# A change to a kernel

A Trainium2 kernel in Tile. Each change is traced through the code before it is run; then its result is given, and at the end why.

## The inputs

The reference program's inputs, by name, type and shape:

~~~text
x: float32 [4, 1024, 256]
ctx_1024: float32 [4, 77, 256]
itok_BxS2_4_31999: int32 [4, 77]
ctxb_2048x64: float32 [4, 77, 64]
mask_1x1xSxS2_if1: int32 [1, 1, 1024, 77]
mask_BxSxS2_bk0: bool [4, 1024, 77]
L0_xattn_A: float32 [64, 64]
L0_xattn_Bmat: float32 [256, 64]
L0_xattn_Cmat: float32 [64, 256]
L0_xattn_W_in: float32 [256, 256]
L0_xattn_b_in: float32 [256]
L0_xattn_W_qkv: float32 [768, 256]
L0_xattn_b_qkv: float32 [768]
L0_xattn_W_o: float32 [256, 256]
L0_xattn_b_o: float32 [256]
L0_xattn_W_prog: float32 [256, 64]
L0_xattn_b_prog: float32 [256]
L0_xattn_g1: float32 [256]
L0_xattn_beta1: float32 [256]
L0_xattn_g2: float32 [256]
L0_xattn_beta2: float32 [256]
L1_xattn_ln_g: float32 [256]
L1_xattn_ln_b: float32 [256]
L1_xattn_wq: float32 [256, 1024]
L1_xattn_bq: float32 [1024]
L1_xattn_wkv: float32 [256, 2048]
L1_xattn_bkv: float32 [2048]
L1_xattn_wo: float32 [1024, 256]
L1_xattn_bo: float32 [256]
L2_xattn_Wq: float32 [256, 256]
L2_xattn_bq: float32 [256]
L2_xattn_Wk: float32 [256, 256]
L2_xattn_bk: float32 [256]
L2_xattn_Wv: float32 [256, 256]
L2_xattn_bv: float32 [256]
L2_xattn_Wo: float32 [256, 256]
L2_xattn_bo: float32 [256]
L2_xattn_ln_g: float32 [256]
L2_xattn_ln_b: float32 [256]
L3_xattn_qn_w: float32 [256]
L3_xattn_qn_b: float32 [256]
L3_xattn_cn_w: float32 [256]
L3_xattn_cn_b: float32 [256]
L3_xattn_n2_w: float32 [256]
L3_xattn_n2_b: float32 [256]
L3_xattn_q_w: float32 [256, 256]
L3_xattn_kv_w: float32 [256, 512]
L3_xattn_proj_w: float32 [256, 256]
L3_xattn_proj_b: float32 [256]
L3_xattn_fc1_w: float32 [256, 1024]
L3_xattn_fc1_b: float32 [1024]
L3_xattn_fc2_w: float32 [1024, 256]
L3_xattn_fc2_b: float32 [256]
~~~

## The kernel

This version passes the check below.

~~~python
from contextlib import ExitStack
import concourse.bass as bass
import concourse.tile as tile
from concourse import mybir
from concourse.masks import make_identity
from concourse._compat import with_exitstack
F32 = mybir.dt.float32
FR = mybir.dt.float32r
BF = mybir.dt.bfloat16
I32 = mybir.dt.int32
U8 = mybir.dt.uint8
AF = mybir.ActivationFunctionType
ALU = mybir.AluOpType
AX = mybir.AxisListType
PSUM = bass.MemoryType.PSUM
DRAM = bass.MemoryType.DRAM
NB, T, D, NK = 4, 1024, 256, 77
EPS = 1e-5
SL = 16
SC = T // SL
SW = (SC + 1) * 2
ROUNDS = 6
NEG = -3.38e38
NT = 2
TB = NT * 128
WA, LA, WB, LB = 6, 2, 4, 10
NX, NE = 6, 4
NCH = 5
ROWS = [128, 128, 128, 128, 104]
def pieces(lo, hi):
    return list(range(lo // 128, (hi - 1) // 128 + 1))
def rounds_of(groups):
    out = []
    for i in range(max(len(g) for g in groups)):
        for j, g in enumerate(groups):
            if i < len(g):
                out.append((j, g[i], i == 0, i == len(g) - 1))
    return out
@with_exitstack
def body(ctx: ExitStack, tc: tile.TileContext, w, out, stop_after=None):
    nc = tc.nc
    pe, dve, act, pool, sp = nc.tensor, nc.vector, nc.scalar, nc.gpsimd, nc.sync
    def mk(p, shape, dt=F32, name="t", **kw):
        if name in SMALL and id(p) in BUFS:
            kw["bufs"] = 8
        elif "bufs" not in kw and name in BUFS.get(id(p), {}):
            kw["bufs"] = BUFS[id(p)][name]
        return p.tile(shape, dt, name=name, tag=kw.pop("tag", name), **kw)
    BUFS = {}
    SMALL = ("lnst", "lnmv", "lnrs", "rs_v", "rs_t", "rs_i", "mx", "sm", "r")
    psS = ctx.enter_context(tc.tile_pool(name="psS", bufs=2, space=PSUM))
    psT = ctx.enter_context(tc.tile_pool(name="psT", bufs=2, space=PSUM))
    psM = ctx.enter_context(tc.tile_pool(name="psM", bufs=2, space=PSUM))
    dr = ctx.enter_context(tc.tile_pool(name="dr", bufs=1, space=DRAM))
    cst = ctx.enter_context(tc.tile_pool(name="cst", bufs=1))
    rctx = ExitStack()
    scn = rctx.enter_context(tc.tile_pool(name="scn", bufs=1, side="right"))
    def bank():
        return psM.tile([128, 512], F32, name="pm", tag="pm")
    def tbank():
        return psT.tile([128, 512], F32, name="pt", tag="pt")
    def row(p, name):
        t = mk(p, [128, w[name].shape[0]], name="r_" + name)
        sp.dma_start(out=t, in_=w[name].partition_broadcast(128))
        return t
    def col(p, ap, n, name):
        t = mk(p, [128, n], name="c_" + name)
        sp.dma_start(out=t, in_=ap.rearrange("(c p) -> p c", p=128))
        return t
    def load_w(p, ap, name):
        c = ap.shape[0] // 128
        t = mk(p, [128, c, ap.shape[1]], name=name)
        sp.dma_start(out=t, in_=ap.rearrange("(c p) n -> p c n", p=128))
        return t
    def split(dst_hi, dst_lo, src):
        act.copy(dst_hi, src)
        dve.tensor_tensor(dst_lo, src, dst_hi, ALU.subtract)
    ident = mk(cst, [128, 128], name="ident")
    make_identity(nc, ident)
    identb = mk(cst, [128, 128], BF, name="identb")
    dve.tensor_copy(identb, ident)
    m8 = mk(cst, [128, 8], name="m8")
    dve.tensor_reduce(m8, ident.rearrange("p (h d) -> p h d", d=16), AX.X, ALU.add)
    m4 = mk(cst, [128, 4], name="m4")
    dve.tensor_reduce(m4, ident.rearrange("p (h d) -> p h d", d=32), AX.X, ALU.add)
    ones = mk(cst, [128, 128], name="ones")
    dve.memset(ones, 1.0)
    hm = mk(cst, [128, NCH, 8], name="hm")
    dve.memset(hm, 1.0)
    pool.affine_select(hm, hm, pattern=[[128, NCH], [-NK, 8]], base=0,
                       channel_multiplier=1, compare_op=ALU.is_ge, fill=0.0)
    pool.affine_select(hm, hm, pattern=[[-128, NCH], [NK, 8]], base=NK - 1,
                       channel_multiplier=-1, compare_op=ALU.is_ge, fill=0.0)
    causal = mk(cst, [128, NK], BF, name="causal")
    dve.memset(causal, 0.0)
    pool.affine_select(causal, causal, pattern=[[-1, NK]], base=0,
                       channel_multiplier=1, compare_op=ALU.is_ge, fill=NEG)
    def transpose_w(src, nchunk, dst, scale_col=None, k=1.0):
        for kc in range(2):
            for o in range(0, nchunk, 4):
                n = min(4, nchunk - o)
                ps = bank()
                for i in range(n):
                    pe.transpose(ps[:, i * 128:(i + 1) * 128],
                                 src[:, o + i, kc * 128:(kc + 1) * 128], ident)
                d = dst[:, kc, o * 128:(o + n) * 128]
                if scale_col is None and k == 1.0:
                    act.copy(d, ps[:, :n * 128])
                elif scale_col is None:
                    dve.tensor_scalar(d, ps[:, :n * 128], k, None, ALU.mult)
                else:
                    dve.tensor_scalar(d, ps[:, :n * 128], scale_col[:, kc:kc + 1], k,
                                      ALU.mult, ALU.mult)
    def col_times_w(wt, vec, n, out_t, k=1.0, add=None):
        ps = bank()
        for m in range(n):
            for kc in range(2):
                pe.matmul(ps[:, m:m + 1], lhsT=wt[:, kc, m * 128:(m + 1) * 128],
                          rhs=vec[:, kc:kc + 1], start=kc == 0, stop=kc == 1)
        if add is None:
            dve.tensor_scalar(out_t, ps[:, :n], k, None, ALU.mult)
        else:
            dve.tensor_tensor(out_t, ps[:, :n], add, ALU.add)
            if k != 1.0:
                dve.tensor_scalar(out_t, out_t, k, None, ALU.mult)
    def split_w(p, src, name):
        h = mk(p, list(src.shape), FR, name=name + "h")
        l = mk(p, list(src.shape), FR, name=name + "l")
        split(h, l, src)
        return h, l
    def mm3(o, a, b, start, stop):
        pe.matmul(o, lhsT=a[0], rhs=b[0], start=start, stop=False)
        pe.matmul(o, lhsT=a[0], rhs=b[1], start=False, stop=False)
        pe.matmul(o, lhsT=a[1], rhs=b[0], start=False, stop=stop)
    def rsqrt(p, y, var, n, rows):
        v = mk(p, [128, n], name="rs_v")[:rows]
        t = mk(p, [128, n], name="rs_t")[:rows]
        i = mk(p, [128, n], I32, name="rs_i")[:rows]
        dve.tensor_scalar(v, var, EPS, None, ALU.add)
        dve.tensor_scalar(i, v.bitcast(I32), 1, None, ALU.logical_shift_right)
        dve.tensor_scalar(y.bitcast(I32), i, -1.0, float(0x5F3759DF), ALU.mult, ALU.add)
        dve.tensor_scalar(v, v, -0.5, None, ALU.mult)
        for _ in range(3):
            dve.tensor_tensor(t, y, y, ALU.mult)
            dve.tensor_tensor(t, t, v, ALU.mult)
            dve.scalar_tensor_tensor(y, t, 1.5, y, ALU.add, ALU.mult)
    def ln_hat(p, src, n, rows=128, eng=None, name="xh"):
        st = mk(p, [128, n, 6], name="lnst")
        mv = mk(p, [128, n, 2], name="lnmv")
        rs = mk(p, [128, n], name="lnrs")
        xh = mk(p, [128, n, D], name=name)
        for i in range(n):
            dve.bn_stats(st[:rows, i], src[:rows, i])
            dve.bn_aggr(mv[:rows, i], st[:rows, i])
        rsqrt(p, rs[:rows], mv[:rows, :, 1], n, rows)
        for i in range(n):
            (eng or dve).tensor_scalar(xh[:rows, i], src[:rows, i], mv[:rows, i, 0:1],
                                       rs[:rows, i:i + 1], ALU.subtract, ALU.mult)
        return xh
    def to_T(xh):
        ps = bank()
        for kc in range(2):
            for i in range(NT):
                o = kc * TB + i * 128
                pe.transpose(ps[:, o:o + 128], xh[:, i, kc * 128:(kc + 1) * 128], ident)
        return ps.rearrange("p (c t) -> p c t", c=2)
    def to_T_split(p, xh, one=False):
        h = mk(p, [128, 2, TB], FR, name="xTh")
        l = mk(p, [128, 2, TB], FR, name="xTl")
        ps = to_T(xh)
        if one:
            act.activation(h, ps, AF.Identity, bias=ones[:, 0:1])
            dve.scalar_tensor_tensor(l, ps, 1.0, h, ALU.add, ALU.subtract)
        else:
            split(h, l, ps)
        return h, l
    def q_proj(p, wq, bq, xT):
        qh = mk(p, [128, 2, TB], FR, name="qTh")
        ql = mk(p, [128, 2, TB], FR, name="qTl")
        ps = bank().rearrange("p (m t) -> p m t", m=2)
        for m in range(2):
            sl = slice(m * 128, (m + 1) * 128)
            for kc in range(2):
                mm3(ps[:, m], (wq[0][:, kc, sl], wq[1][:, kc, sl]),
                    (xT[0][:, kc], xT[1][:, kc]), kc == 0, kc == 1)
        for m in range(2):
            act.activation(qh[:, m], ps[:, m], AF.Identity, bias=bq[:, m:m + 1])
            dve.scalar_tensor_tensor(ql[:, m], ps[:, m], bq[:, m:m + 1], qh[:, m], ALU.add, ALU.subtract)
        return qh, ql
    def stile():
        return psS.tile([128, 2, 512], F32, name="S", tag="S")
    def softmax_a(p, S, mult=None):
        sv = S[:, :, :308].rearrange("p j (h k) -> p j h k", k=NK)
        mx = mk(p, [128, 2, 4], name="mx")
        dve.tensor_reduce(mx, sv, AX.X, ALU.max)
        P = mk(p, [128, 8 * NK], name="P")
        pv = P.rearrange("p (j h k) -> p j h k", j=2, k=NK)
        dve.tensor_tensor(pv, sv, mx[:, :, :, None].broadcast_to([128, 2, 4, NK]), ALU.subtract)
        act.activation(P, P, AF.Exp)
        p8 = P.rearrange("p (h k) -> p h k", k=NK)
        if mult is not None:
            pool.tensor_tensor(p8, p8, mult[:, None, :].broadcast_to([128, 8, NK]), ALU.mult)
        return P
    def softmax_b(p, P, eps=None):
        p8 = P.rearrange("p (h k) -> p h k", k=NK)
        sm = mk(p, [128, 8], name="sm")
        dve.tensor_reduce(sm, p8, AX.X, ALU.add)
        if eps is not None:
            dve.tensor_scalar(sm, sm, eps, None, ALU.add)
        r = mk(p, [128, 8], name="r")
        dve.reciprocal(r, sm)
        pool.tensor_tensor(p8, p8, r[:, :, None].broadcast_to([128, 8, NK]), ALU.mult)
    def units(p, n, scores, done, eps=None, mult=None):
        P = {}
        for u in range(n + 2):
            if u >= 2:
                done(u - 2, P.pop(u - 2))
            if u < n:
                S = stile()
                scores(u, S)
                P[u] = softmax_a(p, S, mult(u) if mult else None)
            if 1 <= u <= n:
                softmax_b(p, P[u - 1], eps)
            if u < n + 1:
                yield
    def evac_T(eT, P, ti):
        for c0, n in ((0, 3), (3, 2)):
            tp = tbank()
            for c in range(c0, c0 + n):
                r = ROWS[c]
                pe.transpose(tp[:r, (c - c0) * 128:(c - c0) * 128 + 128], P[:, c * 128:c * 128 + r], ident)
            v = tp.rearrange("p (c t) -> p c t", t=128)
            if n == 3:
                act.copy(eT[:, c0:c0 + 3, ti * 128:(ti + 1) * 128], v[:, :3])
            else:
                act.copy(eT[:, 3, ti * 128:(ti + 1) * 128], v[:, 0])
                act.copy(eT[:104, 4, ti * 128:(ti + 1) * 128], v[:104, 1])
    def pv(ps, V, eT, off, groups):
        for g, c, st, en in rounds_of(groups):
            r = ROWS[c]
            o = off + g * 32
            pe.matmul(ps[32 * g:32 * g + 32, :], lhsT=V[:r, c, o:o + 32], rhs=eT[:r, c, :],
                      start=st, stop=en, tile_position=(0, 32 * g))
    def tokmm(ps, lhs, rhs, n):
        for t in range(NT):
            for c in range(n):
                pe.matmul(ps[:, t], lhsT=lhs(c, t), rhs=rhs(c), start=c == 0, stop=c == n - 1)
    def out_proj(oT, wo, xb, dst):
        ps = bank().rearrange("p (t d) -> p t d", d=D)
        tokmm(ps, lambda c, t: oT[:, c, t * 128:(t + 1) * 128], lambda c: wo[:, c], 2)
        dve.tensor_tensor(dst, ps, xb, ALU.add)
    def rowb(r):
        return r[:, None, :].broadcast_to([128, NT, D])
    def add_row(p, src, r, name="xb"):
        t = mk(p, [128, NT, D], name=name)
        pool.tensor_tensor(t, src, rowb(r), ALU.add)
        return t
    def toks(ap, b, i):
        return ap[b, i * TB:(i + 1) * TB].rearrange("(i p) d -> p i d", p=128)
    def drive(gens, width, lag):
        gens, live, n = list(gens), [], 0
        while gens or live:
            if gens and len(live) < width and n >= lag:
                live.append(gens.pop(0))
                n = 0
            n += 1
            for g in list(live):
                if next(g, 1) is not None:
                    live.remove(g)
            if not live:
                n = lag
    xcr = mk(scn, [128, 2, NB, NK], name="xcr")
    xch = mk(scn, [128, 2, NB, NK], name="xch")
    with tc.tile_pool(name="ctxp", bufs=2, side="right") as cp:
        for b in range(NB):
            ct = mk(cp, [128, 1, D], name="ct")
            sp.dma_start(out=ct[:NK, 0], in_=w["ctx_1024"][b])
            ch = ln_hat(cp, ct, 1, rows=NK, name="ch")
            ps = bank()
            for i, s in enumerate((ct, ch)):
                for kc in range(2):
                    o = (2 * i + kc) * 128
                    pe.transpose(ps[:, o:o + NK], s[:NK, 0, kc * 128:(kc + 1) * 128], ident[:NK, :NK])
            v = ps.rearrange("p (i c k) -> p i c k", i=2, k=128)
            act.copy(xcr[:, :, b], v[:, 0, :, :NK])
            dve.tensor_copy(xch[:, :, b], v[:, 1, :, :NK])
    def ctx_affine(p, g, b_):
        t = mk(p, [128, 2, NB, NK], name="cn")
        for kc in range(2):
            dve.tensor_scalar(t[:, kc], xch[:, kc], g[:, kc:kc + 1], b_[:, kc:kc + 1], ALU.mult, ALU.add)
        return t
    def k_blockdiag(p, cn, wk, bk, nh, mask, emit):
        pss = []
        for m in range(2):
            ps = bank()
            for kc in range(2):
                pe.matmul(ps[:, :NB * NK], lhsT=wk[:, kc, m * 128:(m + 1) * 128],
                          rhs=cn[:, kc].rearrange("p b k -> p (b k)"), start=kc == 0, stop=kc == 1)
            pss.append(ps)
        for b in range(NB):
            kf = mk(p, [128, 2, nh, NK], name="kf")
            for m in range(2):
                src = pss[m][:, b * NK:(b + 1) * NK][:, None, :].broadcast_to([128, nh, NK])
                mb = mask[:, :, None].broadcast_to([128, nh, NK])
                if bk is None:
                    dve.tensor_tensor(kf[:, m], src, mb, ALU.mult)
                else:
                    dve.scalar_tensor_tensor(kf[:, m], src, bk[:, m:m + 1], mb, ALU.add, ALU.mult)
            emit(b, kf.rearrange("p m h k -> p m (h k)"))
    def v_packed(p, cn, wv, voff, brow, dh, emit):
        nh = D // dh
        for b in range(NB):
            per = mk(p, [128, 2, 3, NK], name="per")
            pool.tensor_copy(per, cn[:, :, b][:, :, None, :].broadcast_to([128, 2, 3, NK]))
            pf = per.rearrange("p c r k -> p c (r k)")
            vp = mk(p, [128, NCH, D], name="vp")
            for c in range(NCH):
                o = (128 * c) % NK
                ps = bank()
                for kc in range(2):
                    pe.matmul(ps[:, :D], lhsT=pf[:, kc, o:o + 128], rhs=wv[:, kc, voff:voff + D],
                              start=kc == 0, stop=kc == 1)
                src = ps[:, :D]
                if brow is not None:
                    dve.tensor_tensor(vp[:, c], src, brow, ALU.add)
                    src = vp[:, c]
                g = nh // 8
                dve.tensor_tensor(vp[:, c].rearrange("p (g h d) -> p g h d", g=g, h=8),
                                  src.rearrange("p (g h d) -> p g h d", g=g, h=8),
                                  hm[:, c][:, None, :, None].broadcast_to([128, g, 8, dh]), ALU.mult)
            emit(b, vp)
    x1m_d = dr.tile([NB, T, D], F32, name="x1m_d")
    s_d = dr.tile([NB, 64, T], F32, name="s_d")
    Ut = mk(scn, [128, SL, SW], name="Ut")
    Z = mk(scn, [128, SL, SW], name="Z")
    AT = mk(cst, [128, 128], name="AT")
    A2 = mk(cst, [128, 128], name="A2")
    dve.memset(A2, 0.0)
    sp.dma_start(out=A2[0:64, 0:64], in_=w["L0_xattn_A"])
    sp.dma_start(out=A2[64:128, 64:128], in_=w["L0_xattn_A"])
    ps = bank()
    pe.transpose(ps[:, :128], A2, ident)
    act.copy(AT, ps[:, :128])
    dve.memset(Ut[:, SL - 1, 0:2], 0.0)
    dve.memset(Z[:, SL - 1, :], 0.0)
    with tc.tile_pool(name="wA", bufs=1, side="right") as wa, tc.tile_pool(name="bA", bufs=1, side="right") as ba:
        g1 = col(wa, w["L0_xattn_g1"], 2, "g1")
        be1 = col(wa, w["L0_xattn_beta1"], 2, "be1")
        g2 = col(wa, w["L0_xattn_g2"], 2, "g2")
        be2 = col(wa, w["L0_xattn_beta2"], 2, "be2")
        bqkv = col(wa, w["L0_xattn_b_qkv"], 6, "bqkv")
        bin_c = col(wa, w["L0_xattn_b_in"], 2, "bin")
        KA, VA = [None] * NB, [None] * NB
        woT = mk(wa, [128, 2, D], name="woT")
        wqT = mk(wa, [128, 2, D], name="wqT")
        bq = mk(wa, [128, 2], name="bq")
        wu = mk(wa, [128, 2, 64], name="wu")
        bu = mk(wa, [128, 1], name="bu")
        bo = row(wa, "L0_xattn_b_o")
        modr = mk(wa, [128, NB, D], name="modr")
        sc = 32 ** -0.5
        with tc.tile_pool(name="pA", bufs=1, side="right") as pa, tc.tile_pool(name="pA2", bufs=2, side="right") as pa2:
            wqkv = load_w(pa, w["L0_xattn_W_qkv"], "wqkv")
            wo = load_w(pa, w["L0_xattn_W_o"], "wo")
            win = load_w(pa, w["L0_xattn_W_in"], "win")
            bmat = load_w(pa, w["L0_xattn_Bmat"], "bmat")
            wprog = load_w(pa, w["L0_xattn_W_prog"], "wprog")
            wT = mk(pa, [128, 2, 768], name="wT")
            transpose_w(wqkv, 6, wT)
            transpose_w(wo, 2, woT)
            for kc in range(2):
                dve.tensor_scalar(wqT[:, kc], wT[:, kc, 0:D], g1[:, kc:kc + 1], sc, ALU.mult, ALU.mult)
            col_times_w(wT, be1, 2, bq, k=sc, add=bqkv[:, 0:2])
            wqA = split_w(wa, wqT, "wqA")
            vb = mk(pa, [128, 2, 128], name="vb")
            dve.tensor_copy(vb, bqkv[:, 4:6, None].broadcast_to([128, 2, 128]))
            ps = bank()
            for kc in range(2):
                pe.matmul(ps[:, :D], lhsT=vb[:, kc], rhs=woT[:, kc], start=kc == 0, stop=kc == 1)
            dve.tensor_tensor(bo, ps[:, :D], bo, ALU.add)
            bu_ps = bank()
            wu_raw = mk(pa, [128, 2, 64], name="wu_raw")
            ps = bank()
            for m in range(2):
                for kc in range(2):
                    pe.matmul(ps[:, m * 64:(m + 1) * 64], lhsT=win[:, kc, m * 128:(m + 1) * 128],
                              rhs=bmat[:, kc], start=kc == 0, stop=kc == 1)
            act.copy(wu_raw, ps[:, :128].rearrange("p (m s) -> p m s", s=64))
            for kc in range(2):
                dve.tensor_scalar(wu[:, kc], wu_raw[:, kc], g2[:, kc:kc + 1], None, ALU.mult)
            for q in (slice(0, 64), slice(64, 128)):
                for kc in range(2):
                    pe.matmul(bu_ps[q, 0:1], lhsT=bmat[:, kc], rhs=bin_c[:, kc:kc + 1], start=kc == 0, stop=False)
                for kc in range(2):
                    pe.matmul(bu_ps[q, 0:1], lhsT=wu_raw[:, kc], rhs=be2[:, kc:kc + 1], start=False, stop=kc == 1)
            act.copy(bu, bu_ps[:, 0:1])
            wpT = mk(pa, [64, D], name="wpT")
            ps = bank()
            for kc in range(2):
                pe.transpose(ps[:64, kc * 128:(kc + 1) * 128], wprog[:, kc], ident)
            act.copy(wpT, ps[:64, :D])
            bprog = row(pa, "L0_xattn_b_prog")
            for b in range(NB):
                cb = mk(pa2, [NK, 64], name="cb")
                sp.dma_start(out=cb, in_=w["ctxb_2048x64"][b])
                ps = bank()
                pe.matmul(ps[:64, 0:1], lhsT=cb, rhs=ones[:NK, 0:1], start=True, stop=True)
                pm = mk(pa2, [64, 128], name="pm_")
                dve.tensor_scalar(pm, ps[:64, 0:1].broadcast_to([64, 128]), 1.0 / NK, None, ALU.mult)
                ps = bank()
                pe.matmul(ps[:, :D], lhsT=pm, rhs=wpT, start=True, stop=True)
                dve.tensor_tensor(modr[:, b], ps[:, :D], bprog, ALU.add)
            cn0 = ctx_affine(pa, g1, be1)
            def emitK0(b, kf):
                h = mk(ba, [128, 2, 4 * NK], FR, name=f"KAh{b}")
                l = mk(ba, [128, 2, 4 * NK], FR, name=f"KAl{b}")
                split(h, l, kf)
                KA[b] = (h, l)
            def emitV0(b, vp):
                VA[b] = vp
            k_blockdiag(pa2, cn0, wT[:, :, D:2 * D], bqkv[:, 2:4], 4, m4, emitK0)
            v_pool = ba
            for b in range(NB):
                pass
            class _P:
                def __init__(self):
                    self.i = 0
                def tile(self, shape, dt, name, tag, **kw):
                    if tag == "vp":
                        self.i += 1
                        return ba.tile(shape, dt, name=f"vpA{self.i}", tag=f"vpA{self.i}")
                    return pa2.tile(shape, dt, name=name, tag=tag, **kw)
            v_packed(_P(), cn0, wT, 2 * D, None, 32, emitV0)
        with tc.tile_pool(name="kA", bufs=2, side="right") as k2:
            BUFS[id(k2)] = dict(xb=6, xh=4, xTh=3, xTl=3, qTh=3, qTl=3, P=6, x1=4, x2T=3, x1m=3, oT=3)
            def stream0(b, i):
                x4 = mk(k2, [128, NT, D], name="x4", bufs=6)
                sp.dma_start(out=x4, in_=toks(w["x"], b, i))
                xb = add_row(k2, x4, bo)
                xh = ln_hat(k2, x4, NT)
                yield
                xT = to_T_split(k2, xh)
                yield
                qT = q_proj(k2, wqA, bq, xT)
                yield
                eT = mk(k2, [128, NCH, TB], name="eT", bufs=3)
                def scores(u, S):
                    tk = slice(u * 128, (u + 1) * 128)
                    for j in range(2):
                        mm3(S[:, j, :308], (qT[0][:, j, tk], qT[1][:, j, tk]),
                            (KA[b][0][:, j], KA[b][1][:, j]), True, True)
                yield from units(k2, NT, scores, lambda u, P: evac_T(eT, P, u))
                yield
                oT = mk(k2, [128, 2, TB], name="oT")
                ps = bank().rearrange("p (u t) -> p u t", u=2)
                for u in range(2):
                    pv(ps[:, u], VA[b], eT, u * 128,
                       [pieces(NK * (4 * u + h), NK * (4 * u + h) + NK) for h in range(4)])
                act.copy(oT, ps)
                yield
                x1 = mk(k2, [128, NT, D], name="x1", bufs=3)
                out_proj(oT, woT, xb, x1)
                xh2 = ln_hat(k2, x1, NT)
                yield
                x2T = mk(k2, [128, 2, TB], name="x2T")
                act.copy(x2T, to_T(xh2))
                x1m = mk(k2, [128, NT, D], name="x1m")
                pool.tensor_tensor(x1m, x1, rowb(modr[:, b]), ALU.add)
                sp.dma_start(out=toks(x1m_d, b, i), in_=x1m)
                yield
                ph = slice(64 * (b // 2), 64 * (b // 2) + 64)
                ps = bank()
                for kc in range(2):
                    pe.matmul(ps[ph, :TB], lhsT=wu[:, kc], rhs=x2T[:, kc], start=kc == 0, stop=kc == 1)
                nch = TB // SL
                uv = Ut.rearrange("p j (c b) -> p b c j", b=2)[ph, b % 2, 1 + i * nch:1 + (i + 1) * nch, :]
                dve.tensor_scalar(uv, ps[ph, :TB].rearrange("p (c j) -> p c j", j=SL), bu[ph, 0:1], None, ALU.add)
            drive([stream0(b, i) for b in range(NB) for i in range(T // TB)], WA, LA)
    dG = dr.tile([NB, 128, 2, 2, 16 * NK], F32, name="dG")
    dVW = dr.tile([NB, 128, 10, D], F32, name="dVW")
    dK = [dr.tile([NB, 128, 2, 2, 8 * NK], F32, name=f"dK{l}") for l in (2, 3)]
    dV = [dr.tile([NB, 128, NCH, D], F32, name=f"dV{l}") for l in (2, 3)]
    csb = ctx.enter_context(tc.tile_pool(name="csb", bufs=1))
    wq2 = [mk(csb, [128, 2, D], FR, name=f"wq2{s}") for s in "hl"]
    wq3 = [mk(csb, [128, 2, D], FR, name=f"wq3{s}") for s in "hl"]
    f1 = [mk(csb, [128, 2, 1024], FR, name=f"f1{s}") for s in "hl"]
    wo2 = mk(csb, [128, 2, D], name="wo2")
    wo3 = load_w(csb, w["L3_xattn_proj_w"], "wo3")
    f2 = load_w(csb, w["L3_xattn_fc2_w"], "f2")
    bq2 = mk(csb, [128, 2], name="bq2")
    bq3 = mk(csb, [128, 2], name="bq3")
    bf1 = mk(csb, [128, 8], name="bf1")
    cmat = mk(csb, [64, D], name="cmat")
    sp.dma_start(out=cmat, in_=w["L0_xattn_Cmat"])
    bo1 = row(csb, "L1_xattn_bo")
    bo2 = row(csb, "L2_xattn_bo")
    g2r = row(csb, "L2_xattn_ln_g")
    b2r = row(csb, "L2_xattn_ln_b")
    bo3 = row(csb, "L3_xattn_proj_b")
    bf2 = row(csb, "L3_xattn_fc2_b")
    m2b = mk(csb, [128, 8, NK], BF, name="m2b")
    m2f = mk(csb, [128, 8, NK], name="m2f")
    def scan_round():
        for j in range(SL):
            ps = bank()
            pe.matmul(ps[:, :2 * SC], lhsT=AT, rhs=(Ut[:, SL - 1, 0:2 * SC] if j == 0 else Ut[:, j - 1, 2:SW]),
                      start=True, stop=False)
            pe.matmul(ps[:, :2 * SC], lhsT=AT, rhs=(Z[:, SL - 1, 0:2 * SC] if j == 0 else Z[:, j - 1, 2:SW]),
                      start=False, stop=True)
            act.activation(Z[:, j, 2:SW], ps[:, :2 * SC], AF.Silu)
    Sv = mk(scn, [128, (SC - 1) * 2], name="Sv")
    for r in range(ROUNDS):
        if r == ROUNDS - 1:
            dve.tensor_copy(Sv, Z[:, SL - 1, 2:2 * SC])
        scan_round()
    with tc.tile_pool(name="pB", bufs=1, side="right") as pb, tc.tile_pool(name="pB2", bufs=2, side="right") as pb2:
        mi = mk(pb, [128, 8, NK], I32, name="mi")
        sp.dma_start(out=mi, in_=w["mask_1x1xSxS2_if1"][0, 0].rearrange("(i p) k -> p i k", p=128))
        dve.tensor_copy(m2f, mi)
        dve.tensor_scalar(m2b, m2f, 0.0, -1e9, ALU.is_equal, ALU.mult)
        w2 = {}
        for n in ("Wq", "Wk", "Wv", "Wo"):
            t = mk(pb2, [128, 2, D], name="w2raw")
            sp.dma_start(out=t, in_=w["L2_xattn_" + n].rearrange("(c p) n -> p c n", p=128))
            w2[n] = wo2 if n == "Wo" else mk(pb, [128, 2, D], name="w2" + n)
            transpose_w(t, 2, w2[n], k=0.25 if n == "Wq" else 1.0)
        split(wq2[0], wq2[1], w2["Wq"])
        bqr = col(pb, w["L2_xattn_bq"], 2, "bq2r")
        dve.tensor_scalar(bq2, bqr, 0.25, None, ALU.mult)
        bk2 = col(pb, w["L2_xattn_bk"], 2, "bk2")
        bv2 = row(pb, "L2_xattn_bv")
        def emitK(l):
            def f(b, kf):
                h = mk(pb2, [128, 2, 2, 8 * NK], FR, name="kst")
                split(h[:, 0], h[:, 1], kf)
                sp.dma_start(out=dK[l][b], in_=h.bitcast(F32))
            return f
        def emitV(l):
            def f(b, vp):
                sp.dma_start(out=dV[l][b], in_=vp)
            return f
        k_blockdiag(pb2, xcr, w2["Wk"], bk2, 8, m8, emitK(0))
        v_packed(pb2, xcr, w2["Wv"], 0, bv2, 16, emitV(0))
        qn_w = col(pb, w["L3_xattn_qn_w"], 2, "qnw")
        qn_b = col(pb, w["L3_xattn_qn_b"], 2, "qnb")
        n2_w = col(pb, w["L3_xattn_n2_w"], 2, "n2w")
        n2_b = col(pb, w["L3_xattn_n2_b"], 2, "n2b")
        cnw = col(pb, w["L3_xattn_cn_w"], 2, "cnw")
        cnb = col(pb, w["L3_xattn_cn_b"], 2, "cnb")
        qw = load_w(pb, w["L3_xattn_q_w"], "qw")
        col_times_w(qw, qn_b, 2, bq3, k=0.25)
        for kc in range(2):
            dve.tensor_scalar(qw[:, kc], qw[:, kc], qn_w[:, kc:kc + 1], 0.25, ALU.mult, ALU.mult)
        split(wq3[0], wq3[1], qw)
        fw = load_w(pb, w["L3_xattn_fc1_w"], "fw")
        fb = col(pb, w["L3_xattn_fc1_b"], 8, "fb")
        col_times_w(fw, n2_b, 8, bf1, add=fb)
        for kc in range(2):
            dve.tensor_scalar(fw[:, kc], fw[:, kc], n2_w[:, kc:kc + 1], None, ALU.mult)
        split(f1[0], f1[1], fw)
        kvw = load_w(pb, w["L3_xattn_kv_w"], "kvw")
        cn3 = ctx_affine(pb2, cnw, cnb)
        k_blockdiag(pb2, cn3, kvw[:, :, 0:D], None, 8, m8, emitK(1))
        v_packed(pb2, cn3, kvw, D, None, 16, emitV(1))
    with tc.tile_pool(name="pC", bufs=1, side="right") as pb, tc.tile_pool(name="pC2", bufs=2, side="right") as pb2:
        lg = col(pb, w["L1_xattn_ln_g"], 2, "lg")
        lb = col(pb, w["L1_xattn_ln_b"], 2, "lb")
        lgr = row(pb, "L1_xattn_ln_g")
        lbr = row(pb, "L1_xattn_ln_b")
        dve.tensor_tensor(lbr, lbr, lgr, ALU.subtract)
        cn1 = ctx_affine(pb2, lg, lb)
        bqc = col(pb, w["L1_xattn_bq"], 8, "bq1")
        bkv = col(pb, w["L1_xattn_bkv"], 16, "bkv1")
        wq1 = load_w(pb, w["L1_xattn_wq"], "wq1")
        wq1T = mk(pb, [128, 8, D], name="wq1T")
        wtl = mk(pb, [128, 8], name="wtl")
        for m in range(8):
            ps = bank()
            for kc in range(2):
                pe.transpose(ps[:, kc * 128:(kc + 1) * 128], wq1[:, kc, m * 128:(m + 1) * 128], ident)
            tmp = mk(pb2, [128, D], name="wtmp")
            dve.tensor_tensor(tmp, ps[:, :D], lbr, ALU.mult)
            dve.tensor_reduce(wtl[:, m:m + 1], tmp, AX.X, ALU.add)
            dve.tensor_tensor(wq1T[:, m], ps[:, :D], lgr, ALU.mult)
        dve.tensor_tensor(wtl, wtl, bqc, ALU.add)
        dve.tensor_scalar(wtl, wtl, 1.0 / D, None, ALU.mult)
        for m in range(8):
            dve.tensor_scalar(wq1T[:, m], wq1T[:, m], wtl[:, m:m + 1], 0.125, ALU.add, ALU.mult)
        wkv = load_w(pb, w["L1_xattn_wkv"], "wkv")
        wo1 = load_w(pb, w["L1_xattn_wo"], "wo1")
        KT = mk(pb, [128, 8, NB, NK], name="KT")
        VT = mk(pb, [128, 8, NB, NK], name="VT")
        for m in range(16):
            ps = bank()
            for kc in range(2):
                pe.matmul(ps[:, :NB * NK], lhsT=wkv[:, kc, m * 128:(m + 1) * 128],
                          rhs=cn1[:, kc].rearrange("p b k -> p (b k)"), start=kc == 0, stop=kc == 1)
            d = (KT if m < 8 else VT)[:, m % 8].rearrange("p b k -> p (b k)")
            dve.tensor_scalar(d, ps[:, :NB * NK], bkv[:, m:m + 1], None, ALU.add)
        Kbd = mk(pb, [128, 8, 2, NK], name="Kbd")
        VS = 282
        Vbd = mk(pb, [128, 128 + 8 * VS], name="Vbd")
        dve.memset(Kbd, 0.0)
        dve.memset(Vbd, 0.0)
        Vv = Vbd[:, 128:].rearrange("p (m s) -> p m s", s=VS)
        for b in range(NB):
            for q in range(2):
                sl = slice(64 * q, 64 * q + 64)
                dve.tensor_copy(Kbd[sl, :, q, :], KT[sl, :, b, :])
                pool.tensor_copy(Vv[sl, :, q * NK:(q + 1) * NK], VT[sl, :, b, :])
            for kc in range(2):
                gst = mk(pb2, [128, 2, 16 * NK], FR, name="gst")
                for p0, n in ((0, 3), (3, 3), (6, 2)):
                    ps = bank()
                    for m in range(p0, p0 + n):
                        pe.matmul(ps[:, (m - p0) * 154:(m - p0 + 1) * 154],
                                  lhsT=wq1T[:, m, kc * 128:(kc + 1) * 128],
                                  rhs=Kbd[:, m].rearrange("p q k -> p (q k)"), start=True, stop=True)
                    split(gst[:, 0, p0 * 154:(p0 + n) * 154], gst[:, 1, p0 * 154:(p0 + n) * 154], ps[:, :n * 154])
                sp.dma_start(out=dG[b][:, :, kc], in_=gst.bitcast(F32))
            for u in range(2):
                vst = mk(pb2, [128, NCH, D], name="vst")
                for c in range(NCH):
                    ms = [m for m in range(4) if 154 * m < 128 * c + 128 and 154 * m + 154 > 128 * c]
                    ps = bank()
                    for i, m in enumerate(ms):
                        mm = 4 * u + m
                        o = 128 + mm * VS + 128 * c - 154 * m
                        pe.matmul(ps[:, :D], lhsT=Vbd[:, o:o + 128], rhs=wo1[:, mm],
                                  start=i == 0, stop=i == len(ms) - 1)
                    act.copy(vst[:, c], ps[:, :D])
                sp.dma_start(out=dVW[b][:, u * NCH:(u + 1) * NCH], in_=vst)
    ne = mk(scn, [128, (SC - 1) * 2], name="ne")
    nm = mk(scn, [128, 1], name="nm")
    fi = mk(scn, [1, 1], I32, name="fi")
    dve.tensor_tensor(ne, Sv, Z[:, SL - 1, 2:2 * SC], ALU.not_equal)
    dve.tensor_reduce(nm, ne, AX.X, ALU.max)
    ps = bank()
    pe.matmul(ps[:1, 0:1], lhsT=nm, rhs=ones[:, 0:1], start=True, stop=True)
    dve.tensor_copy(fi, ps[:1, 0:1])
    with tc.tile_critical():
        rv = nc.values_load(fi[0:1, 0:1], min_val=0, max_val=128)
    with tc.If(rv > 0):
        with tc.For_i(0, SC - ROUNDS, 1):
            scan_round()
    with tc.tile_pool(name="sout", bufs=1, side="right") as so:
        Sf = mk(so, [128, 2, T], name="Sf")
        zv = Z.rearrange("p j (c b) -> p b c j", b=2)
        uv = Ut.rearrange("p j (c b) -> p b c j", b=2)
        for b2 in range(2):
            dve.tensor_tensor(Sf[:, b2].rearrange("p (c j) -> p c j", j=SL), zv[:, b2, 1:, :], uv[:, b2, 1:, :],
                              ALU.add)
            for ph in range(2):
                sp.dma_start(out=s_d[2 * ph + b2], in_=Sf[64 * ph:64 * ph + 64, b2])
    rctx.close()
    with tc.tile_pool(name="bt", bufs=1) as bt, tc.tile_pool(name="kB", bufs=2) as k2:
        BUFS[id(k2)] = dict(x=5, xb=4, xh=2, xTh=4, xTl=4, P=6)
        batch = {}
        def load_batch(b):
            G = mk(bt, [128, 2, 2, 16 * NK], FR, name="G")
            sp.dma_start(out=G.bitcast(F32), in_=dG[b])
            VW = mk(bt, [128, 10, D], name="VW")
            sp.dma_start(out=VW, in_=dVW[b])
            m3u = mk(bt, [128, 8, NK], U8, name="m3u")
            sp.dma_start(out=m3u, in_=w["mask_BxSxS2_bk0"][b].rearrange("(i p) k -> p i k", p=128))
            m3b = mk(bt, [128, 8, NK], BF, name="m3b")
            dve.tensor_scalar(m3b, m3u, NEG, None, ALU.mult)
            batch[b] = dict(G=G, VW=VW, m3b=m3b)
        def load_kv(b, l):
            kt = mk(bt, [128, 2, 2, 8 * NK], FR, name=f"K{l}")
            sp.dma_start(out=kt.bitcast(F32), in_=dK[l][b])
            vt = mk(bt, [128, NCH, D], name=f"V{l}")
            sp.dma_start(out=vt, in_=dV[l][b])
            batch[b][l] = (kt, vt)
        def xt(name="x"):
            return mk(k2, [128, NT, D], name=name)
        def stream(b, i):
            if i == 0:
                load_batch(b)
            bt_ = batch[b]
            xin = xt()
            sp.dma_start(out=xin, in_=toks(x1m_d, b, i))
            st = mk(k2, [64, TB], name="st")
            sp.dma_start(out=st, in_=s_d[b][:, i * TB:(i + 1) * TB])
            yield
            x = xt()
            ps = bank().rearrange("p (t d) -> p t d", d=D)
            tokmm(ps, lambda c, t: st[:, t * 128:(t + 1) * 128], lambda c: cmat, 1)
            dve.tensor_tensor(x, ps, xin, ALU.add)
            yield
            xb = add_row(k2, x, bo1)
            xh = ln_hat(k2, x, NT)
            yield
            xT = to_T_split(k2, xh, one=True)
            yield
            if i == 0:
                load_kv(b, 0)
            G, VW = bt_["G"], bt_["VW"]
            x2 = xt()
            eTs = {}
            def scores(n, S):
                ti, u = n // 2, n % 2
                if u == 0:
                    eTs[ti] = mk(k2, [128, 10, 128], name="eT", bufs=NE)
                tk = slice(ti * 128, (ti + 1) * 128)
                for j in range(2):
                    so = S[:, j, :308]
                    cz = i == 0 and ti == 0
                    if cz:
                        pe.matmul(so, lhsT=identb, rhs=causal[:, None, :].broadcast_to([128, 4, NK]),
                                  start=True, stop=False)
                    gs = slice(u * 616 + j * 308, u * 616 + (j + 1) * 308)
                    for kc in range(2):
                        mm3(so, (xT[0][:, kc, tk], xT[1][:, kc, tk]),
                            (G[:, 0, kc, gs], G[:, 1, kc, gs]), not cz and kc == 0, kc == 1)
            def done(n, P):
                u = n % 2
                evac_T(eTs[n // 2][:, u * NCH:(u + 1) * NCH], P, 0)
            yield from units(k2, 2 * NT, scores, done)
            yield
            po = bank().rearrange("p (t d) -> p t d", d=D)
            for t in range(NT):
                for c in range(10):
                    r = ROWS[c % NCH]
                    pe.matmul(po[:, t], lhsT=eTs[t][:r, c], rhs=VW[:r, c], start=c == 0, stop=c == 9)
                yield
            dve.tensor_tensor(x2, po, xb, ALU.add)
            x = x2
            for l in range(2):
                if l == 0:
                    yield
                    xT = to_T_split(k2, x)
                    yield
                    qT = q_proj(k2, wq2, bq2, xT)
                    mb, wo_, bo_ = m2b, wo2, bo2
                else:
                    xh = ln_hat(k2, x, NT)
                    yield
                    xT = to_T_split(k2, xh)
                    yield
                    qT = q_proj(k2, wq3, bq3, xT)
                    mb, wo_, bo_ = bt_["m3b"], wo3, bo3
                xb = add_row(k2, x, bo_)
                yield
                if i == 0 and l == 0:
                    load_kv(b, 1)
                oT = mk(k2, [128, 2, TB], name="oT")
                pso = None
                K, V = bt_[l]
                eTu = {}
                def scores2(n, S):
                    u, ti = n // NT, n % NT
                    if ti == 0:
                        eTu[u] = mk(k2, [128, NCH, TB], name="eT", bufs=NE)
                    gi = i * NT + ti
                    tk = slice(ti * 128, (ti + 1) * 128)
                    for j in range(2):
                        so = S[:, j, :308]
                        pe.matmul(so, lhsT=identb, rhs=mb[:, gi][:, None, :].broadcast_to([128, 4, NK]),
                                  start=True, stop=False)
                        ks = slice(j * 308, (j + 1) * 308)
                        mm3(so, (qT[0][:, u, tk], qT[1][:, u, tk]),
                            (K[:, 0, u, ks], K[:, 1, u, ks]), False, True)
                def done2(n, P):
                    u, ti = n // NT, n % NT
                    evac_T(eTu[u], P, ti)
                    if ti == NT - 1 and u == 0:
                        later.append(u)
                later = []
                def pv_u(u):
                    ps = bank()
                    pv(ps[:, :TB], V, eTu[u], u * 128, [pieces(154 * g, 154 * g + 154) for g in range(4)])
                    act.copy(oT[:, u], ps[:, :TB])
                for _ in units(k2, 2 * NT, scores2, done2, eps=1e-9 if l == 0 else None,
                               mult=(lambda n: m2f[:, i * NT + n % NT]) if l == 0 else None):
                    yield
                    if later:
                        pv_u(later.pop())
                yield
                pv_u(1)
                yield
                xn = xt()
                out_proj(oT, wo_, xb, xn)
                if l == 0:
                    xh = ln_hat(k2, xn, NT)
                    x = xt()
                    pool.tensor_tensor(x, xh, rowb(g2r), ALU.mult)
                    pool.tensor_tensor(x, x, rowb(b2r), ALU.add)
                else:
                    x = xn
                yield
            xb = add_row(k2, x, bf2)
            xh = ln_hat(k2, x, NT)
            yield
            xT = to_T_split(k2, xh)
            yield
            y = xt()
            h = mk(k2, [128, 8, TB], name="h", bufs=1)
            for j0 in range(0, 8, 2):
                ps = bank().rearrange("p (m t) -> p m t", m=2)
                for j in range(j0, j0 + 2):
                    js = slice(j * 128, (j + 1) * 128)
                    for kc in range(2):
                        mm3(ps[:, j - j0], (f1[0][:, kc, js], f1[1][:, kc, js]),
                            (xT[0][:, kc], xT[1][:, kc]), kc == 0, kc == 1)
                    act.activation(h[:, j], ps[:, j - j0], AF.Gelu, bias=bf1[:, j:j + 1])
                yield
            po = bank().rearrange("p (t d) -> p t d", d=D)
            for t in range(NT):
                for j in range(8):
                    pe.matmul(po[:, t], lhsT=h[:, j, t * 128:(t + 1) * 128], rhs=f2[:, j],
                              start=j == 0, stop=j == 7)
                yield
            dve.tensor_tensor(y, po, xb, ALU.add)
            sp.dma_start(out=toks(out, b, i), in_=y)
        drive([stream(b, i) for b in range(NB) for i in range(T // TB)], WB, LB)
_INS = ["x", "ctx_1024", "ctxb_2048x64", "mask_1x1xSxS2_if1", "mask_BxSxS2_bk0",
        "L0_xattn_A", "L0_xattn_Bmat", "L0_xattn_Cmat", "L0_xattn_W_in", "L0_xattn_b_in", "L0_xattn_W_qkv",
        "L0_xattn_b_qkv", "L0_xattn_W_o", "L0_xattn_b_o", "L0_xattn_W_prog", "L0_xattn_b_prog", "L0_xattn_g1",
        "L0_xattn_beta1", "L0_xattn_g2", "L0_xattn_beta2",
        "L1_xattn_ln_g", "L1_xattn_ln_b", "L1_xattn_wq", "L1_xattn_bq", "L1_xattn_wkv", "L1_xattn_bkv",
        "L1_xattn_wo", "L1_xattn_bo",
        "L2_xattn_Wq", "L2_xattn_bq", "L2_xattn_Wk", "L2_xattn_bk", "L2_xattn_Wv", "L2_xattn_bv", "L2_xattn_Wo",
        "L2_xattn_bo", "L2_xattn_ln_g", "L2_xattn_ln_b",
        "L3_xattn_qn_w", "L3_xattn_qn_b", "L3_xattn_cn_w", "L3_xattn_cn_b", "L3_xattn_n2_w", "L3_xattn_n2_b",
        "L3_xattn_q_w", "L3_xattn_kv_w", "L3_xattn_proj_w", "L3_xattn_proj_b", "L3_xattn_fc1_w",
        "L3_xattn_fc1_b", "L3_xattn_fc2_w", "L3_xattn_fc2_b"]
def kernel(**inputs):
    import numpy as np
    import concourse.bacc as bacc
    from concourse.bass_utils import run_bass_kernel_spmd
    nc = bacc.Bacc("TRN2", target_bir_lowering=False, num_devices=1)
    arrays, w = {}, {}
    for name in _INS:
        a = np.ascontiguousarray(inputs[name])
        arrays[f"in_{name}"] = a
        w[name] = nc.dram_tensor(f"in_{name}", a.shape, mybir.dt.from_np(a.dtype), kind="ExternalInput").ap()
    out = nc.dram_tensor("out_0", (NB, T, D), F32, kind="ExternalOutput").ap()
    with tile.TileContext(nc) as tc:
        body(tc, w, out)
    r = run_bass_kernel_spmd(nc, [arrays], core_ids=[0])
    return r.results[0]["out_0"]
~~~

## The check

Each version is built for the chip and then run in the instruction-level simulator with its race detector on. The run must end, and the outputs must be finite and agree with the reference within bounds. A version can fail by a data race, a semaphore race, a deadlock, NaN or inf, wrong values, a read of memory that it has not written, or a refusal by the build. The simulator fills memory that was never written with NaN and refuses most reads of bytes that still belong to an earlier tile. Tile gives a tile its slot at its first write; tiles of one tag take their slots in the order in which the code first writes them, while other ready work may be reordered; a deadlock over slots is found when the kernel is built.

## Change 1, to the kernel above

~~~diff
--- before.py
+++ after.py
@@ -475,7 +475,8 @@
                 nch = TB // SL
                 uv = Ut.rearrange("p j (c b) -> p b c j", b=2)[ph, b % 2, 1 + i * nch:1 + (i + 1) * nch, :]
                 dve.tensor_scalar(uv, ps[ph, :TB].rearrange("p (c j) -> p c j", j=SL), bu[ph, 0:1], None, ALU.add)
-            drive([stream0(b, i) for b in range(NB) for i in range(T // TB)], WA, LA)
+            with tc.manual_schedule():
+                drive([stream0(b, i) for b in range(NB) for i in range(T // TB)], WA, LA)
     dG = dr.tile([NB, 128, 2, 2, 16 * NK], F32, name="dG")
     dVW = dr.tile([NB, 128, 10, D], F32, name="dVW")
     dK = [dr.tile([NB, 128, 2, 2, 8 * NK], F32, name=f"dK{l}") for l in (2, 3)]
@@ -661,23 +662,23 @@
             sp.dma_start(out=G.bitcast(F32), in_=dG[b])
             VW = mk(bt, [128, 10, D], name="VW")
             sp.dma_start(out=VW, in_=dVW[b])
-            m3u = mk(bt, [128, 8, NK], U8, name="m3u")
-            sp.dma_start(out=m3u, in_=w["mask_BxSxS2_bk0"][b].rearrange("(i p) k -> p i k", p=128))
-            m3b = mk(bt, [128, 8, NK], BF, name="m3b")
-            dve.tensor_scalar(m3b, m3u, NEG, None, ALU.mult)
-            batch[b] = dict(G=G, VW=VW, m3b=m3b)
+            batch[b] = dict(G=G, VW=VW)
         def load_kv(b, l):
             kt = mk(bt, [128, 2, 2, 8 * NK], FR, name=f"K{l}")
             sp.dma_start(out=kt.bitcast(F32), in_=dK[l][b])
             vt = mk(bt, [128, NCH, D], name=f"V{l}")
             sp.dma_start(out=vt, in_=dV[l][b])
             batch[b][l] = (kt, vt)
+            if l == 0:
+                return
+            m3u = mk(bt, [128, 8, NK], U8, name="m3u")
+            sp.dma_start(out=m3u, in_=w["mask_BxSxS2_bk0"][b].rearrange("(i p) k -> p i k", p=128))
+            m3b = mk(bt, [128, 8, NK], BF, name="m3b")
+            dve.tensor_scalar(m3b, m3u, NEG, None, ALU.mult)
+            batch[b]["m3b"] = m3b
         def xt(name="x"):
             return mk(k2, [128, NT, D], name=name)
         def stream(b, i):
-            if i == 0:
-                load_batch(b)
-            bt_ = batch[b]
             xin = xt()
             sp.dma_start(out=xin, in_=toks(x1m_d, b, i))
             st = mk(k2, [64, TB], name="st")
@@ -688,13 +689,14 @@
             tokmm(ps, lambda c, t: st[:, t * 128:(t + 1) * 128], lambda c: cmat, 1)
             dve.tensor_tensor(x, ps, xin, ALU.add)
             yield
+            if i == 0:
+                load_batch(b)
+            bt_ = batch[b]
             xb = add_row(k2, x, bo1)
             xh = ln_hat(k2, x, NT)
             yield
             xT = to_T_split(k2, xh, one=True)
             yield
-            if i == 0:
-                load_kv(b, 0)
             G, VW = bt_["G"], bt_["VW"]
             x2 = xt()
             eTs = {}
@@ -723,10 +725,11 @@
                 for c in range(10):
                     r = ROWS[c % NCH]
                     pe.matmul(po[:, t], lhsT=eTs[t][:r, c], rhs=VW[:r, c], start=c == 0, stop=c == 9)
-                yield
             dve.tensor_tensor(x2, po, xb, ALU.add)
             x = x2
             for l in range(2):
+                if i == 0:
+                    load_kv(b, l)
                 if l == 0:
                     yield
                     xT = to_T_split(k2, x)
@@ -742,8 +745,6 @@
                     mb, wo_, bo_ = bt_["m3b"], wo3, bo3
                 xb = add_row(k2, x, bo_)
                 yield
-                if i == 0 and l == 0:
-                    load_kv(b, 1)
                 oT = mk(k2, [128, 2, TB], name="oT")
                 pso = None
                 K, V = bt_[l]
@@ -803,17 +804,20 @@
                     for kc in range(2):
                         mm3(ps[:, j - j0], (f1[0][:, kc, js], f1[1][:, kc, js]),
                             (xT[0][:, kc], xT[1][:, kc]), kc == 0, kc == 1)
-                    act.activation(h[:, j], ps[:, j - j0], AF.Gelu, bias=bf1[:, j:j + 1])
-                yield
+                for j in range(j0, j0 + 2):
+                    dve.tensor_scalar(h[:, j], ps[:, j - j0], bf1[:, j:j + 1], None, ALU.add)
+                yield
+            act.activation(h, h, AF.Gelu)
+            yield
             po = bank().rearrange("p (t d) -> p t d", d=D)
             for t in range(NT):
                 for j in range(8):
                     pe.matmul(po[:, t], lhsT=h[:, j, t * 128:(t + 1) * 128], rhs=f2[:, j],
                               start=j == 0, stop=j == 7)
-                yield
             dve.tensor_tensor(y, po, xb, ALU.add)
             sp.dma_start(out=toks(out, b, i), in_=y)
-        drive([stream(b, i) for b in range(NB) for i in range(T // TB)], WB, LB)
+        with tc.manual_schedule():
+            drive([stream(b, i) for b in range(NB) for i in range(T // TB)], WB, LB)
 _INS = ["x", "ctx_1024", "ctxb_2048x64", "mask_1x1xSxS2_if1", "mask_BxSxS2_bk0",
         "L0_xattn_A", "L0_xattn_Bmat", "L0_xattn_Cmat", "L0_xattn_W_in", "L0_xattn_b_in", "L0_xattn_W_qkv",
         "L0_xattn_b_qkv", "L0_xattn_W_o", "L0_xattn_b_o", "L0_xattn_W_prog", "L0_xattn_b_prog", "L0_xattn_g1",
~~~

### Trace

1. Hunks in order.
 a. The `stream0` `drive(...)` runs under `tc.manual_schedule()`. It touches every tag of `kA` plus the PSUM tags `pm`, `pt`, `S`.
 b. `m3u`/`m3b` move from `load_batch` to `load_kv` with `l == 1`. These are single-slot tags of `bt`.
 c. `load_batch` and `bt_ = batch[b]` move from the first segment of `stream` to the third.
 d. `load_kv(b, 0)` and `load_kv(b, 1)` move to the head of the `for l` loop. Tags are `K0`, `V0`, `K1`, `V1`.
 e. The `yield` inside both `po` loops goes.
 f. The fc1 bias becomes `dve.tensor_scalar` from PSUM into `h`, then one in-place `act.activation(h, h, AF.Gelu)` and one extra `yield`.
 g. The second `drive` also runs under `tc.manual_schedule()`.

2. Meaning of `manual_schedule`. Its body is not printed; the name suggests that instructions stay in emitted order. The hazard is then sharp: a first write that needs a slot whose last reader is emitted later could wait for ever. So the strict test below asks that every tag fit in emission order. If reordering remained, the old freedom would remain too.

3. First drive: offsets. `stream0` segments: 0 load, `xb`, `xh`; 1 `xT`; 2 `q_proj`; 3 to 6 `units` with u=0..3; 7 `oT`; 8 `x1`, `xh2`; 9 `x2T`, `x1m`; 10 `uv`. That is 11 ticks. Starts come every 2 ticks. At tick 10 live streams began at 0, 2, 4, 6, 8, so the sixth starts. At tick 12 the first is gone and five are live, so the lag stays 2. Within a tick, older streams emit first.

4. First drive: slots.
 - `xb` (6) lives 0 to 8; the offset-8 reader is emitted before the offset-0 writer, so four are live.
 - `xh` (4) lives 0–1 and 8–9, at most two live.
 - `xTh` (3) lives 1–2. `qTh` (3) lives 2–4.
 - `P` (6) is written at 3 and 4, read by `evac_T` at 5 and 6, so few are live.
 - `eT` (3) is first written at 5 and read at 7; the offset-7 stream precedes the offset-5 one.
 - `oT` 7–8, `x1` (`bufs=3`) 8–9, `x2T` 9–10, each within three. `x4` begins and ends in offset 0.
 No writer precedes its slot's last reader. PSUM tiles from `bank()`, `tbank()` and `stile()` never survive a `yield` here.

5. Second drive: offsets after the edits. 0 `xin`, `st`; 1 `x`; 2 `load_batch`, `xb`, `xh`; 3 `xT`; 4 to 9 `units` (scores at 4–7, `done` at 6–9); 10 all `po`, `x2`, `load_kv(b, 0)`; 11 `xT`; 12 `q_proj`, `xb`; 13 to 18 units with `pv_u(0)` at 17; 19 `pv_u(1)`; 20 `out_proj`, `xh`, `x`; 21 `load_kv(b, 1)`, `xh`; 22 `xT`; 23 `q_proj`, `xb`; 24 to 29 units with `pv_u(0)` at 28; 30 `pv_u(1)`; 31 `out_proj`; 32 `xb`, `xh`; 33 `xT`; 34 to 37 fc1; 38 Gelu; 39 `po` and store. Length 40. At tick 40 the first stream has left at 39, so three are live and the start happens at exactly lag 10 with `WB = 4`.

6. Does a batch load overtake the last reader of the previous batch? Stream 4 starts at tick 40; stream 3 at tick 30.
 - `G`: rewritten at 42, last read in scores at 37.
 - `VW`: rewritten at 42, last read at 40.
 - `K0`, `V0`: rewritten at 50; last `V0` read is `pv_u(1)` at 49.
 - `K1`, `V1`: rewritten at 61; last `V1` read is at 60.
 - `m3b`: rewritten at 61; last scores read at 57.
 Each is emitted after, by one tick at the tightest. At the old position, `load_batch` at tick 40 would have sat close to `VW`; the moved line `if i == 0: load_batch(b)` settles it. Batches 2 and 3 repeat with 40 added, and the tail only removes streams.

7. Names before first read. `bt_["m3b"]` is read at offset 21 of stream 4b, right after `load_kv(b, l)` with l=1 sets `batch[b]["m3b"]` on the same dictionary. Streams i=1..3 arrive 10 to 30 ticks later. `batch[b]` is looked up at offset 2, after stream 4b created it. `K, V = bt_[l]` follows `load_kv` for both l. Nothing is read unset.

8. Tag `x`, five slots. Lives: xin 0–1, x 1–2, x2 10–12, xn 20, x 20–23, xn 31–32, y 39. First writes in a period: 20a, 20b, 10, 0, 31, 1, 39. Five back, each is over in time: before 20a the previous 10 (over at 12); before 20b the previous 0; before 10 the previous 31; before 0 the previous 1; before 31 the previous 39; before 1 this 20a, already read within offset 20; before 39 this 20b, over at 23. `x2` and `y` are called early, yet the slot comes with the first write. It fits, with five live at phase 1.

9. `xb`, four slots: 2–10, 12–20, 23–31, 32–39. Each reuses its own predecessor's slot, finished at phases 0, 0, 1, 9 before phases 2 and 3. Fits.
 `xh`, two slots, tightest: written at 20, 21, 32, 2. In phase 2 the offset-32 write takes the slot of 20, finished. Offset 22 then transposes the tile of 21, and only afterwards does offset 2 write. Older-first order closes that. The 32 and 2 tiles are read at phase 3.

10. `xTh`: 3–7, 11–12, 22–23, 33–37 over four slots; same-kind reuse, fits. `qTh` has two: 12–16 and 23–27, fits. `oT` has two: 17–20 and 28–31, fits. `st` 0–1.
 `P`, six: writes 13; 24, 14, 4; 25, 15, 5; 26, 16, 6; 27, 7. Write 5 needs tile 13, released by `done` at 15 in the same tick by an older stream. Write 26 follows its own `done(0)`, releasing 24; write 7 needs 15, released at 17 before it. Fits, six live.
 `eT`, four: 6–10, 8–10, 15–17, 17–19, 26–28, 28–30. At phase 8 offset 28 emits `pv_u(0)` before `done(2)` writes, then offset 8 writes: four live exactly. `pv_u` is emitted on resumption ahead of the next `units` step, which closes it.

11. The fc1 edit. `dve.tensor_scalar` reads one fp32 PSUM operand with a [P,1] SBUF scalar and writes SBUF, which is legal for VectorE. Both matmul groups finish before the reads are emitted; the second group's `start` clears bits, not data, as the Trainium skill's PSUM page states, so half 0 survives. Bias then Gelu equals the fused form. All eight columns of `h` are written by offset 37, before the Gelu at 38. `h` has one slot: lives 34–39, and the next stream writes at its own 34, five ticks later.

12. Removed yields in the `po` loops keep each bank inside a segment, so two `pm` slots suffice in emission order. Waits and dependencies remain generated; no manual semaphore is touched. SBUF sizes are unchanged.

13. Weighing. The chief danger is a slot cycle under fixed order, and all tags close, some by exactly one tick. The riskiest new access is the `V1` reload at tick 61 against `pv_u(1)` at 60, closed by the `load_kv(b, l)` position at the loop head. The remaining doubt is the unprinted behaviour of `manual_schedule`. The forecast is a pass.

Verdict before the run: it passes the check (chance of passing: 88 in 100).

### Result

The version passed the check.

## Why change 1 passed

A near version deadlocked:

~~~text
DeadlockException: Deadlock detected!
Tile m3b_6876 (needed by I-6877, InstTensorScalarPtr from kernel.py::668) is waiting for a slot of tag 'm3b' (without tag= or offset=, a tile's tag is its name) of pool 'bt' (bufs=1); all of that tag's slots are held by m3b_4790.
If the tiles on a line above must be live at the same time, raise bufs= for their tag or give some of them another tag.
  line 837, in kernel: with tile.TileContext(nc) as tc:
~~~

From that version to this one:

~~~diff
--- before.py
+++ after.py
@@ -663,9 +663,5 @@
             VW = mk(bt, [128, 10, D], name="VW")
             sp.dma_start(out=VW, in_=dVW[b])
-            m3u = mk(bt, [128, 8, NK], U8, name="m3u")
-            sp.dma_start(out=m3u, in_=w["mask_BxSxS2_bk0"][b].rearrange("(i p) k -> p i k", p=128))
-            m3b = mk(bt, [128, 8, NK], BF, name="m3b")
-            dve.tensor_scalar(m3b, m3u, NEG, None, ALU.mult)
-            batch[b] = dict(G=G, VW=VW, m3b=m3b)
+            batch[b] = dict(G=G, VW=VW)
         def load_kv(b, l):
             kt = mk(bt, [128, 2, 2, 8 * NK], FR, name=f"K{l}")
@@ -674,4 +670,11 @@
             sp.dma_start(out=vt, in_=dV[l][b])
             batch[b][l] = (kt, vt)
+            if l == 0:
+                return
+            m3u = mk(bt, [128, 8, NK], U8, name="m3u")
+            sp.dma_start(out=m3u, in_=w["mask_BxSxS2_bk0"][b].rearrange("(i p) k -> p i k", p=128))
+            m3b = mk(bt, [128, 8, NK], BF, name="m3b")
+            dve.tensor_scalar(m3b, m3u, NEG, None, ALU.mult)
+            batch[b]["m3b"] = m3b
         def xt(name="x"):
             return mk(k2, [128, NT, D], name=name)
@@ -802,6 +805,9 @@
                         mm3(ps[:, j - j0], (f1[0][:, kc, js], f1[1][:, kc, js]),
                             (xT[0][:, kc], xT[1][:, kc]), kc == 0, kc == 1)
-                    act.activation(h[:, j], ps[:, j - j0], AF.Gelu, bias=bf1[:, j:j + 1])
-                yield
+                for j in range(j0, j0 + 2):
+                    dve.tensor_scalar(h[:, j], ps[:, j - j0], bf1[:, j:j + 1], None, ALU.add)
+                yield
+            act.activation(h, h, AF.Gelu)
+            yield
             po = bank().rearrange("p (t d) -> p t d", d=D)
             for t in range(NT):
~~~

The place where the near version broke is the single `m3b` slot of pool `bt`. In the fixed emission order that `tc.manual_schedule()` appears to impose, stream 4 of that version rewrites `m3b` for the next batch, while stream 3 still needs the old tile in the `l == 1` scores.

Streams start every 10 ticks, so stream 3 starts at 30 and its `m3b` reads come at offsets 24 to 27, ticks 54 to 57.

The near version wrote `m3b` in `load_batch`, at offset 2 of stream 4: tick 42, fifteen ticks before the last reader is emitted. The write waited for a slot that only later instructions could free. That matches the message: `m3b_6876`, needed by I-6877, waits and `m3b_4790` holds the only slot (likely the first batch pair; the message names no batches).

The passing version writes it in `load_kv` after `if l == 0: return`, so at offset 21, tick 61, after tick 57. The name still exists in time: `load_kv(b, l)` sets `batch[b]["m3b"]` before `bt_["m3b"]` is read.

The original kernel also wrote `m3b` early, but without `manual_schedule`, where other ready work may be reordered past the waiting write.

The rule comes from the message and the code: in fixed order, where a slot's last reader depends on work queued behind the next first write, that reader must be emitted before the write.

On a chip. No chip run of this version is shown, and a pass in the simulator leaves that open.

The trace in hindsight. The forecast was right. Step 6 decided it: "`m3b`: rewritten at 61; last scores read at 57" recounts correctly, and the near version's failure is that same count with 42 in place of 61.

Step 7 has one wrong offset: `load_kv(b, l)` sets `m3b` at offset 21, but `bt_["m3b"]` is looked up after `q_proj`, at offset 23, as step 5's own listing implies. The slip is harmless, because the name is still set before it is read.

Step 13 names the `V1` reload as the riskiest access. Its one-tick margin is real, but the near run broke on `m3b`. Step 2 rested on a guess about the unprinted `manual_schedule`. The near deadlock fits its strict reading, and the pass settles that the tags of both drives fit.

To carry over. When a software-pipelined loop is put under a fixed emission order, check for each single-slot tag that the last read by the older stream is emitted before the newer stream's first write, counting in ticks; a load placed well before its use can deadlock.
